# A change to a kernel

A Trainium2 kernel in raw Bass. Each change is traced through the code before it is run; then its result is given, and at the end why.

## The inputs

From the reference program:

~~~python
kernel_name = 'mk_gnn_ffn_d4_gnn_r8_9f68f3'
~~~

The reference program's inputs, by name, type and shape:

~~~text
x: float32 [2500, 256]
src: int32 [80000]
dst: int32 [80000]
L0_gnn_W_l: float32 [256, 256]
L0_gnn_W_r: float32 [256, 256]
L0_gnn_b_r: float32 [256]
L0_ffn_Wr: float32 [256, 8]
L0_ffn_br: float32 [8]
L0_ffn_W1: float32 [8, 256, 512]
L0_ffn_b1: float32 [8, 512]
L0_ffn_W2: float32 [8, 512, 256]
L0_ffn_b2: float32 [8, 256]
L0_ffn_gamma: float32 [256]
L0_ffn_beta: float32 [256]
L1_gnn_W: float32 [256, 256]
L1_gnn_b: float32 [256]
L1_gnn_gamma: float32 [256]
L1_gnn_beta: float32 [256]
L1_ffn_router_w1: float32 [256, 128]
L1_ffn_router_b1: float32 [128]
L1_ffn_router_w2: float32 [128, 6]
L1_ffn_router_b2: float32 [6]
L1_ffn_expert_w1: float32 [6, 256, 256]
L1_ffn_expert_b1: float32 [6, 256]
L1_ffn_expert_w2: float32 [6, 256, 256]
L1_ffn_expert_b2: float32 [6, 256]
L1_ffn_expert_w3: float32 [6, 256, 256]
L1_ffn_expert_b3: float32 [6, 256]
L2_gnn_W1: float32 [256, 1024]
L2_gnn_b1: float32 [1024]
L2_gnn_W2: float32 [1024, 256]
L2_gnn_b2: float32 [256]
L2_ffn_gamma: float32 [256]
L2_ffn_beta: float32 [256]
L2_ffn_Wr: float32 [256, 8]
L2_ffn_br: float32 [8]
L2_ffn_W1: float32 [8, 256, 512]
L2_ffn_b1: float32 [8, 512]
L2_ffn_W2: float32 [8, 512, 256]
L2_ffn_b2: float32 [8, 256]
L3_gnn_W: float32 [256, 64]
L3_gnn_Wl: float32 [4, 64]
L3_gnn_Wr: float32 [4, 64]
L3_gnn_b: float32 [64]
L3_ffn_Wr: float32 [256, 8]
L3_ffn_br: float32 [8]
L3_ffn_W1: float32 [8, 256, 256]
L3_ffn_b1: float32 [8, 256]
L3_ffn_g1: float32 [8, 256]
L3_ffn_be1: float32 [8, 256]
L3_ffn_m1: float32 [8, 256]
L3_ffn_v1: float32 [8, 256]
L3_ffn_W2: float32 [8, 256, 256]
L3_ffn_b2: float32 [8, 256]
L3_ffn_g2: float32 [8, 256]
L3_ffn_be2: float32 [8, 256]
L3_ffn_m2: float32 [8, 256]
L3_ffn_v2: float32 [8, 256]
L3_ffn_Wo: float32 [8, 256, 256]
L3_ffn_bo: float32 [8, 256]
~~~

## The kernel

This version passes the check below. Parts that the changes do not touch are left out, as marked.

~~~python
from contextlib import ExitStack
import concourse.bass as bass
from concourse import mybir
F32 = mybir.dt.float32
F32R = mybir.dt.float32r
F16 = mybir.dt.float16
I32 = mybir.dt.int32
ALU = mybir.AluOpType
ACT = mybir.ActivationFunctionType
AX = mybir.AxisListType
P = 128
N = 2500
D = 256
DK = D // P
NT = -(-N // P)
NP = NT * P
BLK = 512
NB = NP // BLK
TB = BLK // P
# ... lines 20 to 43 left out
ds = bass.ds
HEADS, DO = 4, 64
DA = DO + 1
PW = 4 * DA
class Steps:
    def __init__(self, eng, sem, base=0):
        self.eng, self.sem, self.n = eng, sem, base
    def step(self, ins):
        ins.then_inc(self.sem, 1)
        self.n = self.n + 1
    def join(self, ins):
        self.step(ins)
        self.eng.wait_ge(self.sem, self.n)
class Mem:
    pass
def rows(ap):
    return ap.rearrange("(k p) n -> p k n", p=P)
def per_partition(ap):
    return ap.rearrange("(k p) -> p k", p=P)
def phase_setup(nc, m, x, src, dst):
    sem = nc.alloc_semaphore
    main_in, tail_in, edges_in = sem("main_in"), sem("tail_in"), sem("edges_in")
    tail_zeroed, made, dve_own = sem("tail_zeroed"), sem("consts_made"), sem("setup_dve")
    turned, turned_rng, turned_row = sem("edges_turned"), sem("range_turned"), sem("range_row")
    full = N // P
    NH = NS // 2
# ... lines 70 to 87 left out
        def _(sp):
            sp.dma_start(edge_i[0:NG, 0, :], src.rearrange("(p e) -> p e", p=NG)).then_inc(edges_in, 16)
            sp.dma_start(edge_i[0:NG, 1, :], dst.rearrange("(p e) -> p e", p=NG)).then_inc(edges_in, 16)
            sp.dma_start(m.x[:, 0:full, :], x[0:full * P, :].rearrange("(t p) d -> p t d", p=P)).then_inc(main_in, 16)
            sp.wait_ge(tail_zeroed, 1)
            sp.dma_start(m.x[0:N - full * P, full, :], x[full * P:N, :]).then_inc(tail_in, 16)
            sp.wait_ge(main_in, 16)
            sp.wait_ge(tail_in, 16)
# ... lines 96 to 173 left out
        def _(act):
            act.wait_ge(made, 1)
            act.activation(m.spare_col[:, 0:1], m.ones[:, 0:1], ACT.Sqrt)
            act.wait_ge(turned, 2 * GC)
            for i in range(2):
                act.activation(m.edge_col[:, i, 0:NCOL, :].rearrange("p (g k) d -> p k g d", k=GC),
                               ps[:, 2 * i:2 * i + 2, :, :].rearrange("p b q n -> p (b q) n")[:, 0:GC, 0:NG].unsqueeze(3)
                               .to_broadcast([P, GC, NG, 2]), ACT.Copy)
# ... lines 182 to 210 left out
    sem = nc.alloc_semaphore
    dve_own, root, spread, diag, copied, topped, top_turned = (
        sem(f"deg_{s}") for s in ("dve", "root", "spread", "diag", "copied", "topped", "top_turned"))
    loaded, w_turned, w_copied = (sem(f"wturn_{s}") for s in ("loaded", "turned", "copied"))
    x_turned, x_copied = sem("x_turned"), sem("x_copied")
    consts, flagged, ranked, picked, numbered, indexed, fetched, kept, stored, written = (
        sem(f"spare_{s}") for s in ("consts", "flagged", "ranked", "picked", "numbered", "indexed", "fetched",
                                    "kept", "stored", "rows_written"))
# ... lines 219 to 243 left out
        def _(sp):
            for i, (w, _o) in enumerate(mats):
                sp.dma_start(w_in[:, i, :, :], rows(w)).then_inc(loaded, 16)
            for landed, count in all_stored:
                sp.wait_ge(landed, count)
            sp.sem_inc(written, 1)
            sp.wait_ge(kept, 1)
            sp.dma_start(m.A_high[NT - 1, first:P, :], low[first:P, 1, :]).then_inc(stored, 16)
            sp.wait_ge(stored, 16)
# ... lines 253 to 380 left out
    sem = nc.alloc_semaphore
# ... lines 382 to 572 left out
def phase_norm(nc, m, name, src, out, outT=None, gamma=None, beta=None, scale=None, finish=None, kept=None, twice=False):
    sem = nc.alloc_semaphore
    dve_own, want_root, root, rooted, normed, ready = (
        sem(f"{name}_{s}") for s in ("dve", "want_root", "root", "rooted", "normed", "ready"))
# ... lines 577 to 580 left out
    with (
        nc.sbuf_tensor(f"{name}_st", [P, NT, 6], F32) as st,
        nc.sbuf_tensor(f"{name}_mean", [P, NT], F32) as mean,
        nc.sbuf_tensor(f"{name}_var", [P, NT], F32) as var,
# ... lines 585 to 593 left out
        def _(sp):
            if gamma is not None:
                sp.dma_start(gb[:, 1, :], beta.partition_broadcast(P)).then_inc(affine_in, 16)
                sp.dma_start(gb[:, 0, :], gamma.partition_broadcast(P)).then_inc(affine_in, 16)
            if kept is not None:
                for b in range(NB):
                    sp.wait_ge(ready, (b + 1) * TB)
                    sp.dma_start(kept[b * BLK:(b + 1) * BLK, :].rearrange("(t p) d -> p t d", p=P),
                                 part(out, b)).then_inc(stored, 16)
                sp.wait_ge(stored, 16 * NB)
# ... lines 604 to 640 left out
        def _(pool):
            if shift_x:
                pool.wait_ge(affine_in, 32)
                for b in range(NB):
                    xv = part(m.x, b)
                    pool.tensor_tensor(xv, xv, gb[:, 1:2, :].to_broadcast([P, TB, D]), ALU.add).then_inc(shifted, 1)
# ... lines 647 to 675 left out
def phase_gather(nc, m, name, y, kind, w=None, w_self=None, bias=None, gamma=None, beta=None, kept=None):
    sem = nc.alloc_semaphore
# ... lines 678 to 682 left out
    with (
# ... lines 684 to 690 left out
        nc.sbuf_tensor(f"{name}_stat", [P, 2, 3, NT], F32) as stat,
# ... lines 692 to 694 left out
        nc.psum_tensor(f"{name}_lin", [P, TB, D], F32) as lin,
        nc.psum_tensor(f"{name}_lin2", [P, TB, D], F32) as lin2,
        nc.psum_tensor(f"{name}_nps", [P, DK, BLK], F32) as nps,
# ... lines 698 to 895 left out
def softmax_steps(own, dve, exp, lg, top, tmp, T, EX):
    def wide(a):
        return a.unsqueeze(2).to_broadcast([P, T, EX])
    own.join(dve.tensor_reduce(top, lg, AX.X, ALU.max))
    own.join(dve.tensor_tensor(lg, lg, wide(top), ALU.subtract))
    exp()
    own.join(dve.tensor_reduce(tmp, lg, AX.X, ALU.add))
    own.join(dve.reciprocal(tmp, tmp))
    own.join(dve.tensor_tensor(lg, lg, wide(tmp), ALU.mult))
# ... lines 905 to 922 left out
def top2_steps(own, dve, exp, lg, s, no, wd, T, EX):
    def wide(a):
        return a.unsqueeze(2).to_broadcast([P, T, EX])
    top2_picks(own, dve, lg, s, no, T, EX)
    top2_weights(own, dve, exp, s)
    own.join(dve.tensor_tensor(s.hot1, s.hot1, wide(s.w1), ALU.mult))
    own.join(dve.tensor_tensor(s.hot2, s.hot2, wide(s.w2), ALU.mult))
    own.join(dve.tensor_tensor(wd, s.hot1, s.hot2, ALU.add))
def weight_views(m, widths):
    flat, at, views = m.xn[:, :, :].rearrange("p t d -> p (t d)"), 0, []
    for w_in, w_out in zip([D] + widths, widths + [D]):
        size = 2 * (w_in // P) * w_out
# ... lines 935 to 1058 stand in the diff
    r.EX, r.RB, r.held, r.func, r.mats = EX, RB, held, func, mats
    r.NH = NH = len(widths)
    NL = NH + 1
    r.outs = outs = widths + [D]
    r.KT = KT = [w // P for w in [D] + widths]
    r.FT = FT = [w // P for w in widths]
# ... lines 1065 to 1071 left out
    loaded, dve_own, want_exp, exped, logits, pe_hid, act_hid, consts = (
        sem(f"{name}_{s}") for s in ("loaded", "dve", "want_exp", "exped", "logits", "pe_hid", "act_hid", "consts"))
    counted, ranked, hot_high, hot_part, hot_low, ordered, rows_in, bias_turned, known, bo_in = (
# ... lines 1075 to 1078 left out
    r.w_in = [[sem(f"{name}_w{i}_in{u}") for u in range(2)] for i in range(NL)]
    KR = 1 if kind == "mlp" else DK
# ... lines 1081 to 1086 left out
    with ExitStack() as ctx:
        sb = lambda n, shape, dt=F32: ctx.enter_context(nc.sbuf_tensor(f"{name}_{n}", shape, dt))
# ... lines 1089 to 1091 left out
        r.b_sb = [sb(f"b{i}", [P, EX, FT[i]]) for i in range(NH)]
        r.bo_sb = sb("bo", [P, EX, D])
        with ExitStack() as wctx:
# ... lines 1095 to 1098 left out
            with ExitStack() as rctx:
                rb = lambda n, shape, dt=F32: rctx.enter_context(nc.sbuf_tensor(f"{name}_{n}", shape, dt))
                b_rows = [rb(f"b_rows{i}", [EX * FT[i], P]) for i in range(NH)]
                wr_sb, br_sb = rb("wr", [P, KR, EX]), rb("br", [P, EX])
# ... lines 1103 to 1253 left out
                        def exp():
                            dve.sem_inc(want_exp, 1)
                            asked[0] += 1
                            dve.wait_ge(exped, asked[0])
# ... lines 1258 to 1316 left out
def routed_blocks(nc, m, name, r):
    sem = nc.alloc_semaphore
    EX, RT, RB, NBK, NH, FT, KT = r.EX, r.RT, r.RB, r.NBK, r.NH, r.FT, r.KT
    XB, YB = 4, 2
# ... lines 1321 to 1323 left out
    PARTS = ((0, 0), (0, 1), (1, 0))
# ... lines 1325 to 1342 left out
    with ExitStack() as ctx:
        sb = lambda n, shape, dt=F32: ctx.enter_context(nc.sbuf_tensor(f"{name}_{n}", shape, dt))
# ... lines 1345 to 1348 left out
        tps = ctx.enter_context(nc.psum_tensor(f"{name}_tps", [P, TPB, DK, RB], F32))
        h_ps = [ctx.enter_context(nc.psum_tensor(f"{name}_hps{i}", [P, FT[i], BLK], F32)) for i in range(NH)]
        y_ps = ctx.enter_context(nc.psum_tensor(f"{name}_yps", [P, 2, BLK // D, D], F32))
        with nc.Block() as block:
            @block.sync
            def _(sp):
                def weights(i, b):
                    if b + 2 < NBK:
                        sp.wait_ge(w_low[i], b + 1)
                        r.load_weights(sp, b + 2, i)
                stages(weights, nothing, nothing, nothing)
# ... lines 1360 to 1480 left out
def routed_sum(nc, m, name, pair_w, pair_y):
    sem = nc.alloc_semaphore
# ... lines 1483 to 1485 left out
    with nc.sbuf_tensor(f"{name}_pairs", [P, 2, NT, D], F32) as pairs, nc.Block() as block:
        @block.sync
        def _(sp):
            for b in range(NB):
                whole = min(TB, N // P - b * TB)
                for u in range(2):
                    row = u * NP + b * BLK
                    sp.dma_start(pairs[:, u, b * TB:b * TB + whole, :],
                                 pair_y[row:row + whole * P, :].rearrange("(t p) d -> p t d", p=P)).then_inc(got[b], 16)
                    if whole < TB:
                        row += whole * P
                        sp.dma_start(pairs[0:first, u, NT - 1, :], pair_y[row:row + first, :]).then_inc(got[b], 16)
        @block.vector
        def _(dve):
            own = Steps(dve, own_sem)
            for b in range(NB):
                dve.wait_ge(got[b], 64 if b == NB - 1 else 32)
                for u in range(2):
                    for t in range(b * TB, (b + 1) * TB):
                        R = first if t == NT - 1 else P
                        ins = dve.scalar_tensor_tensor(m.x[0:R, t, :], pairs[0:R, u, t, :], pair_w[0:R, u, t:t + 1],
                                                       m.x[0:R, t, :], ALU.mult, ALU.add)
# ... lines 1508 to 1515 stand in the diff
    KT = [DK] + FT
    NL = NH + 1
    YC, HC = TB + 1, FT[-1] + 1
    w_in = [sem(f"{name}_w_in{u}") for u in range(2)]
# ... lines 1520 to 1526 stand in the diff
    h_low = [sem(f"{name}_h{i}_low") for i in range(NH)]
    if picked:
        RX, wr, br, bout = picked
# ... lines 1530 to 1535 stand in the diff
        xT_flat = m.xT[:, :, :].rearrange("p k n -> p (k n)")
        w_sb, h_sb, h_at = weight_views(m, widths), [], 0
        for i in range(NH):
# ... lines 1539 to 1541 left out
        b_sb = [sb(f"b{i}", [P, 2, 2, FT[i]]) for i in range(NH)]
# ... lines 1543 to 1545 left out
        PARTS = ((0, 0), (0, 1), (1, 0))
        if picked:
            r = Mem()
            wr_sb, br_sb = sb("wr", [P, DK, RX]), sb("br", [P, RX])
            lg, wd, mean = sb("lg", [P, 1, RX]), sb("wd", [P, 1, RX]), sb("mean", [P, DK])
            spare = m.xn[:, :, :].rearrange("p t d -> p (t d)")[:, NT * D - 1024:]
            bo_sb, mean_w, w_row = spare[:, 0:D], spare[:, D:2 * D].rearrange("p (k n) -> p k n", k=DK), spare[:, 2 * D:2 * D + P]
# ... lines 1553 to 1558 stand in the diff
            v_rows = [sb(f"vr{i}", [EX * FT[i], 5, P]) for i in range(NH)]
            v_sb = [sb(f"v{i}", [P, 5, EX * FT[i]]) for i in range(NH)]
            kept = [nc.dram_tensor(f"{name}_kept{i}", (P, 2, EX * FT[i]), F32, kind="Internal").ap() for i in range(NH)]
        h_ps = [ctx.enter_context(nc.psum_tensor(f"{name}_hps{i}", [P, FT[i], BLK], F32)) for i in range(NH)]
        y_ps = ctx.enter_context(nc.psum_tensor(f"{name}_yps", [P, TB, BLK], F32))
        block = ctx.enter_context(nc.Block())
        per_pair = 2 * NB
        pairs = EX // 2
        def load_pair(eng, e2):
            for u in range(2):
                e = e2 * 2 + u
                if picked:
# ... lines 1571 to 1586 stand in the diff
            for i in range(lo, hi):
                eng.tensor_tensor(w_parts[i][1][:, u, :, :], w_sb[i][:, u, :, :], w_parts[i][0][:, u, :, :].bitcast(F32),
                                  ALU.subtract).then_inc(w_low[u], 1)
        @block.sync
        def _(sp):
            if picked:
                sp.dma_start(wr_sb[:, :, :], rows(wr)).then_inc(r_loaded, 16)
# ... lines 1594 to 1608 stand in the diff
        @block.gpsimd
        def _(pool):
            low_weights(pool, 0, 0, first_low)
            low_weights(pool, 0, 1, 0)
            if pairs > 1:
                with pool.Fori(1, pairs) as e2:
                    for u in range(2):
                        low_weights(pool, e2, u, 0)
        @block.tensor
        def _(pe):
            def layer0(e2, v):
                u, b = v // NB, v % NB
                n = e2 * per_pair + v
                if b == 0:
                    pe.wait_ge(w_low[u], (e2 + 1) * NL)
# ... lines 1624 to 1645 left out
            def last(e2, v):
# ... lines 1647 to 1649 left out
                for q in range(TB):
                    tokens = min(P, width(b) - q * P)
# ... lines 1652 to 1658 left out
            def pair(e2, more):
                for v in range(per_pair):
                    if NH == 2:
                        layer1(e2, v)
                    if v + 1 < per_pair:
                        layer0(e2, v + 1)
# ... lines 1665 to 1670 stand in the diff
                    R = EX * FT[i]
                    for j in range(5):
                        pe.transpose(y_ps[:, i, j * R:(j + 1) * R], v_rows[i][:, j, :], m.ident[0:R, 0:R]).then_inc(bn_root, 1)
                pe.wait_ge(bn_dve, 1)
            if picked:
                logits, mix = y_ps[:, 0, D:D + RX], y_ps[:, 2, D:2 * D]
                pe.wait_ge(r_loaded, 48)
# ... lines 1678 to 1681 left out
                pe.wait_ge(w_ready, 1)
                pe.transpose(y_ps[0:RX, 1, D:D + P], wd[:, 0, :], m.ident[:, :]).then_inc(r_pe, 1)
                pe.wait_ge(w_turned, 1)
                pe.matmul(mix, w_row[0:RX, :], bo_sb[0:RX, :], start=True, stop=True).then_inc(mixed, 1)
            pe.sem_inc(y_mm, YC)
# ... lines 1687 to 1692 stand in the diff
            pair(pairs - 1, False)
        @block.scalar
# ... lines 1695 to 1704 stand in the diff
                if i == NH - 1:
                    act.wait_ge(y_mm, n * TB + (YC - TB))
# ... lines 1707 to 1713 stand in the diff
                    scale = 1.0 if bn is None else b_sb[i][:, u, 1, f:f + 1]
                    act.wait_ge(h_low[i], n * FT[i] + (f + 1))
                    w = width(b)
                    act.activation(h_sb[i][:, f, 0:w], h_ps[i][:, f, 0:w], func, bias=bias, scale=scale)
# ... lines 1718 to 1724 stand in the diff
                cut = slice(b * BLK, (b + 1) * BLK)
                act.activation(x_parts[0][:, :, cut], m.xT[:, :, cut], ACT.Copy).then_inc(x_high, 1)
            def pair(e2, more):
# ... lines 1728 to 1738 left out
            if picked:
                act.activation(x_parts[0][:, 1, 0:N], m.xT[:, 1, 0:N], ACT.Copy, accum_out=mean[:, 1:2]).then_inc(x_high, 1)
                act.activation(x_parts[0][:, 0, 0:N], m.xT[:, 0, 0:N], ACT.Copy).then_inc(x_high, 1)
                for i, ap in enumerate((lg[:, :, :], lg[:, :, :], r.d)):
                    act.wait_ge(want_exp, i + 1)
# ... lines 1744 to 1753 stand in the diff
                with act.Fori(0, pairs - 1) as e2:
                    pair(e2, True)
            pair(pairs - 1, False)
        @block.vector
        def _(dve):
            if not picked:
                dve.sem_inc(y_add, TB)
# ... lines 1761 to 1784 stand in the diff
                def exp():
                    dve.sem_inc(want_exp, 1)
                    asked[0] += 1
                    dve.wait_ge(exped, asked[0])
                L, no = lg[:, :, :], m.expert_no[:, 0:1, 0:RX]
# ... lines 1790 to 1792 left out
                dve.tensor_copy(mean_w[:, :, :], mean[:, :].unsqueeze(2).to_broadcast([P, DK, P])).then_inc(mean_in, 1)
                dve.wait_ge(r_loaded, 48)
# ... lines 1795 to 1806 left out
                dve.sem_inc(picks_made, 1)
                top2_weights(r_own, dve, exp, r)
                r_own.step(dve.tensor_tensor(r.hot1, r.hot1, r.w1.unsqueeze(2).to_broadcast([P, 1, RX]), ALU.mult))
                r_own.step(dve.tensor_copy(m.pair_w[:, 0:1], r.w1))
                r_own.step(dve.tensor_copy(m.pair_w[:, 1:2], r.w2))
# ... lines 1812 to 1825 stand in the diff
                for b in range(NB):
                    v = dest[:, b * TB:(b + 1) * TB, :]
                    dve.tensor_tensor(v, v, y_ps[:, 2, D:2 * D].unsqueeze(1).to_broadcast([P, TB, D]), ALU.add)
                dve.sem_inc(y_add, TB)
            def low(i, e2, v):
                n = e2 * per_pair + v
                for f in range(FT[i]):
                    dve.wait_ge(h_act[i], (n + 1) * FT[i] + (f + 1))
                    w = width(v % NB)
                    dve.tensor_tensor(h_parts[i][1][:, v % 2, f, 0:w], h_sb[i][:, f, 0:w],
                                      h_parts[i][0][:, v % 2, f, 0:w].bitcast(F32), ALU.subtract).then_inc(h_low[i], 1)
            def pair(e2, more):
                for v in range(per_pair):
# ... lines 1839 to 1844 left out
                    elif more:
                        low(0, e2 + 1, 0)
                    for q in range(TB):
                        t = b * TB + q
                        dve.wait_ge(y_mm, n * TB + (q + 1 + YC))
# ... lines 1850 to 1862 stand in the diff
            pair(pairs - 1, False)
def phase_add_row(nc, m, name, row):
    sem = nc.alloc_semaphore
    row_in = sem(f"{name}_in")
    with nc.sbuf_tensor(f"{name}_row", [P, D], F32) as r, nc.Block() as block:
        @block.sync
        def _(sp):
            sp.dma_start(r[:, :], row.partition_broadcast(P)).then_inc(row_in, 16)
        @block.vector
        def _(dve):
            dve.wait_ge(row_in, 16)
            dve.tensor_tensor(m.x[:, :, :], m.x[:, :, :], r[:, :].unsqueeze(1).to_broadcast([P, NT, D]), ALU.add)
def phase_attention(nc, m, W, Wl, Wr, b):
    H = HEADS
    GRP = 2
    IT = H // GRP * NB
    QN = NT // 4
    RING, ARING, PARTS = 13, 4, 4
    first = N - (NT - 1) * P
    CAP = EXP_TOP - 3.0
    sem = nc.alloc_semaphore
    w_in, xl_mm, xl_out, el_mm, el_out, el_kept, xl_done, own_sem, consts = (
        sem(f"att_{n}") for n in ("w_in", "xl_mm", "xl_out", "el_mm", "el_out", "el_kept", "xl_done", "dve", "consts"))
    peaks, peaks_turned, peak_diag, peak_mm, picked, placed, spare_mm, ask, told = (
# ... lines 1887 to 1889 left out
    masked, used, plain_a, used_plain, evicted, acc_read, fin_done, exp_done, tail = (
        sem(f"att_{n}") for n in ("masked", "mask_used", "plain_a", "plain_used", "evicted", "acc_read", "fin",
                                  "exp", "tail"))
    a_in = [sem(f"att_a_in{i}") for i in range(4)]
    el_in = [sem(f"att_el_in{i}") for i in range(2)]
    with ExitStack() as ctx:
        def sb(n, shape, dt=F32):
            return ctx.enter_context(nc.sbuf_tensor(f"att_{n}", shape, dt))
        w_sb = sb("w", [P, DK, DO])
# ... lines 1899 to 1903 left out
        bias = sb("bias", [P, DO])
        acc = sb("acc", [P, max(2 * TB * (GRP + 1) * PW, NT * (2 * DA + H + DA + max(P, 2 * DA)))])
        plain = sb("plain", [P, ARING, BLK], F32R)
        S = sb("masked", [P, RING, BLK], F32R)
        o, fin, neg = sb("o", [P, TB, GRP, DA]), sb("fin", [P, TB, GRP, DO]), sb("neg", [P, TB, GRP, DO])
        rs = sb("rs", [P, 2, TB, GRP])
        ps = ctx.enter_context(nc.psum_tensor("att_ps", [P, 8, BLK], F32))
        xl_parts = sb("xl_parts", [P, NT, H, PW], F32R)
        X = [xl_parts[:, :, g * GRP:(g + 1) * GRP, :] for g in range(H // GRP)]
# ... lines 1913 to 2054 left out
                def low(i):
                    dve.wait_ge(high_done, i + 1)
                    xh = X[i // 2 // GRP][:, :, i // 2 % GRP, :]
                    own.step(dve.tensor_tensor(xh[:, :, DA:2 * DA], part[i % PARTS], xh[:, :, 0:DA], ALU.subtract))
                    lows.append(own.n)
# ... lines 2060 to 2065 left out
        with nc.Block() as block:
            @block.sync
            def _(sp):
                for it in range(1, IT):
                    for i in range(4):
                        seen = (i + 1) * QN
                        sp.wait_ge(masked, (it - 1) * GRP * NT + (GRP - 1) * NT + seen)
                        sp.wait_ge(plain_a, (it - 1) * NT + seen)
                        counts(sp, it, i)
                    if it + 1 < IT:
                        sp.wait_ge(masked, it * GRP * NT)
                        lines(sp, it + 1)
# ... lines 2078 to 2145 left out
            def _(act):
# ... lines 2147 to 2155 left out
                def exps(it):
                    act.wait_ge(fin_done, it + 1)
                    act.activation(neg[:, :, :, :], fin[:, :, :, :], ACT.Exp).then_inc(exp_done, 1)
                for it in range(IT):
                    for t in range(NT):
                        n = it * NT + t
                        act.wait_ge(a_in[t // QN], 16 * (it + 1))
                        if n >= ARING:
                            act.wait_ge(used_plain, n - ARING + 1)
                        act.activation(plain[:, n % ARING, :], A[:, t, :], ACT.Copy).then_inc(plain_a, 1)
# ... lines 2166 to 2168 left out
                    if it:
                        exps(it - 1)
                    for u in range(1, GRP):
                        evict(it, u)
                evict(IT - 1, GRP)
# ... lines 2174 to 2200 stand in the diff
    with nc.Block() as block:
        @block.sync
        def _(sp):
            sp.dma_start(out[0:full * P, :].rearrange("(t p) d -> p t d", p=P), m.x[:, 0:full, :]).then_inc(stored, 16)
            sp.dma_start(out[full * P:N, :], m.x[0:N - full * P, full, :]).then_inc(stored, 16)
            sp.wait_ge(stored, 32)
def program(nc, i, out, upto=99):
# ... lines 2208 to 2211 left out
    with ExitStack() as ctx:
        def sb(name, shape, dt=F32):
            return ctx.enter_context(nc.sbuf_tensor(name, shape, dt))
        m.x = sb("x_tok", [P, NT, D])
        m.xT = sb("x_feat", [P, DK, NP])
        m.ident, m.ones = sb("ident", [P, P]), sb("ones", [P, P])
        m.zeros16, m.half16 = sb("zeros16", [P, P], F16), sb("half16", [P, P], F16)
        m.expert_no = sb("expert_no", [P, NT, 8])
# ... lines 2220 to 2228 left out
        m.wd = sb("route_w", [P, NT, 8])
# ... lines 2230 to 2237 left out
        m.wl, m.wr, m.wg = (turned.enter_context(nc.sbuf_tensor(n, [P, DK, D], F32)) for n in ("wl_t", "wr_t", "wg_t"))
# ... lines 2239 to 2254 left out
        mats3 = expert_mats(i["L3_ffn_W1"], i["L3_ffn_W2"], i["L3_ffn_Wo"])
        phases = [
# ... lines 2257 to 2259 left out
            lambda: phase_experts(nc, m, "e0", 2, ACT.Gelu, [FH], expert_mats(i["L0_ffn_W1"], i["L0_ffn_W2"]),
                                  expert_bias(i["L0_ffn_b1"]), m.o,
                                  picked=(8, i["L0_ffn_Wr"], i["L0_ffn_br"], i["L0_ffn_b2"])),
# ... lines 2263 to 2277 left out
            lambda: phase_norm(nc, m, "n8", m.x, m.o, m.xT, gamma=i["L2_ffn_gamma"], beta=i["L2_ffn_beta"], kept=m.xn_rows,
                               twice=True),
            lambda: without_tiles("e3", phase_routed, "e3", "top", 8, i["L2_ffn_Wr"], i["L2_ffn_br"], [FH],
                                  [i["L2_ffn_W1"], i["L2_ffn_W2"]], [i["L2_ffn_b1"]], i["L2_ffn_b2"], ACT.Gelu, BLK // 2, True),
# ... lines 2282 to 2292 stand in the diff
            if phase is drop_turned:
                phase()
                continue
# ... lines 2296 to 2313 left out
~~~

## The check

Each version is built for the chip and then run in the instruction-level simulator with its race detector on. The run must end, and the outputs must be finite and agree with the reference within bounds. A version can fail by a data race, a semaphore race, a deadlock, NaN or inf, wrong values, a read of memory that it has not written, or a refusal by the build. The simulator fills memory that was never written with NaN and refuses most reads of bytes that still belong to an earlier tile.

## Change 1, to the kernel above

~~~diff
--- before.py
+++ after.py
@@ -935,124 +935,6 @@
         views.append(flat[:, at:at + size].rearrange("p (u k n) -> p u k n", u=2, k=w_in // P))
         at += size
     return views
-def phase_route(nc, m, name, kind, EX, wr, br, bout, dest, base, wr1=None, br1=None, ahead=None):
-    sem = nc.alloc_semaphore
-    T = NT
-    loaded, dve_own, act_own, want_exp, exped, pe_own, pe_hid, act_hid, w_ready, mixed, added, w_turned = (
-        sem(f"{name}_{s}") for s in ("loaded", "dve", "act", "want_exp", "exped", "pe", "pe_hid", "act_hid",
-                                     "w_ready", "mixed", "added", "w_turned"))
-    ahead_in = sem(f"{name}_ahead_in")
-    KR = 1 if kind == "mlp" else DK
-    s = Mem()
-    with ExitStack() as ctx:
-        sb = lambda n, shape, dt=F32: ctx.enter_context(nc.sbuf_tensor(f"{name}_{n}", shape, dt))
-        wr_sb = sb("wr", [P, KR, EX])
-        br_sb = sb("br", [P, EX])
-        bo_sb = sb("bo", [P, D])
-        lg = sb("lg", [P, T, EX])
-        s.m1, s.i1, s.m2, s.i2, s.d, s.w1, s.w2, s.tmp = (
-            sb(n, [P, T])[:, :] for n in ("m1", "i1", "m2", "i2", "d", "w1", "w2", "tmp"))
-        s.hot1, s.hot2, s.rest = (sb(n, [P, T, EX])[:, :, :] for n in ("hot1", "hot2", "rest"))
-        wT = sb("wT", [P, NT, P])
-        w1_sb = sb("w_hid", [P, DK, P])
-        b1_sb = sb("b_hid", [P, 1])
-        hid = sb("hid", [P, NP]) if kind == "mlp" else None
-        psl = ctx.enter_context(nc.psum_tensor(f"{name}_psl", [P, NT, EX], F32))
-        psh = ctx.enter_context(nc.psum_tensor(f"{name}_psh", [P, 2, BLK], F32))
-        pst = ctx.enter_context(nc.psum_tensor(f"{name}_pst", [P, 2, TB, P], F32))
-        psm = ctx.enter_context(nc.psum_tensor(f"{name}_psm", [P, 2, BLK], F32))
-        block = ctx.enter_context(nc.Block())
-        nload = 5 if kind == "mlp" else 3
-        no = m.expert_no[:, 0:T, 0:EX]
-        @block.sync
-        def _(sp):
-            sp.dma_start(wr_sb[:, :, :], rows(wr)).then_inc(loaded, 16)
-            sp.dma_start(br_sb[:, :], br.partition_broadcast(P)).then_inc(loaded, 16)
-            sp.dma_start(bo_sb[0:EX, :], bout).then_inc(loaded, 16)
-            if kind == "mlp":
-                sp.dma_start(w1_sb[:, :, :], rows(wr1)).then_inc(loaded, 16)
-                sp.dma_start(b1_sb[:, :], per_partition(br1), allow_slow_non_contiguous=True).then_inc(loaded, 16)
-            if ahead is not None:
-                widths, mats = ahead
-                for view, w in zip(weight_views(m, widths), mats):
-                    sp.dma_start(view[:, 0, :, :], w(0)).then_inc(ahead_in, 16)
-                sp.wait_ge(ahead_in, 16 * len(mats))
-        @block.tensor
-        def _(pe):
-            pe.wait_ge(loaded, 16 * nload)
-            if kind == "mlp":
-                for b in range(NB):
-                    if b >= 2:
-                        pe.wait_ge(act_hid, b - 1)
-                    for k in range(DK):
-                        mm = pe.matmul(psh[:, b % 2, :], w1_sb[:, k, :], m.xT[:, k, b * BLK:(b + 1) * BLK],
-                                       start=(k == 0), stop=(k == DK - 1))
-                    mm.then_inc(pe_hid, 1)
-                for t in range(NT):
-                    pe.wait_ge(act_hid, t // TB + 1)
-                    mm = pe.matmul(psl[:, t, :], hid[:, t * P:(t + 1) * P], wr_sb[:, 0, :], start=True, stop=True)
-                mm.then_inc(pe_own, 1)
-            else:
-                for t in range(NT):
-                    for k in range(DK):
-                        mm = pe.matmul(psl[:, t, :], m.xT[:, k, t * P:(t + 1) * P], wr_sb[:, k, :],
-                                       start=(k == 0), stop=(k == DK - 1))
-                mm.then_inc(pe_own, 1)
-            pe.wait_ge(w_ready, 1)
-            for b in range(NB):
-                if b >= 2:
-                    pe.wait_ge(w_turned, b - 1)
-                for q in range(TB):
-                    mm = pe.transpose(pst[0:EX, b % 2, q, :], m.wd[:, b * TB + q, 0:EX], m.ident[:, :])
-                mm.then_inc(pe_own, 1)
-            for c in range(NT // 2):
-                pe.wait_ge(w_turned, 2 * c // TB + 1)
-                if c >= 2:
-                    pe.wait_ge(added, c - 1)
-                for i in range(2):
-                    mm = pe.matmul(psm[:, c % 2, i * D:(i + 1) * D], wT[0:EX, 2 * c + i, :], bo_sb[0:EX, :],
-                                   start=True, stop=True)
-                mm.then_inc(mixed, 1)
-        @block.scalar
-        def _(act):
-            if kind == "mlp":
-                act.wait_ge(loaded, 16 * nload)
-                for b in range(NB):
-                    act.wait_ge(pe_hid, b + 1)
-                    act.activation(hid[:, b * BLK:(b + 1) * BLK], psh[:, b % 2, :], ACT.Relu,
-                                   bias=b1_sb[:, 0:1]).then_inc(act_hid, 1)
-            exps = {"mlp": [lg, s.d], "top": [s.d], "dense": [lg]}[kind]
-            for i, what in enumerate(exps):
-                ap = what if what is s.d else lg[:, :, :]
-                act.wait_ge(want_exp, i + 1)
-                act.activation(ap, ap, ACT.Exp).then_inc(exped, 1)
-            for b in range(NB):
-                act.wait_ge(pe_own, 1 + b + 1)
-                act.activation(wT[0:EX, b * TB:(b + 1) * TB, :], pst[0:EX, b % 2, :, :], ACT.Copy).then_inc(w_turned, 1)
-        @block.vector
-        def _(dve):
-            own = Steps(dve, dve_own)
-            asked = [0]
-            def exp():
-                dve.sem_inc(want_exp, 1)
-                asked[0] += 1
-                dve.wait_ge(exped, asked[0])
-            L = lg[:, :, :]
-            dve.wait_ge(loaded, 16 * nload)
-            dve.wait_ge(pe_own, 1)
-            own.join(dve.tensor_tensor(L, psl[:, 0:T, :], br_sb[:, :].unsqueeze(1).to_broadcast([P, T, EX]), ALU.add))
-            if kind != "top":
-                softmax_steps(own, dve, exp, L, s.m1, s.tmp, T, EX)
-            wd = m.wd[:, 0:T, 0:EX]
-            if kind == "dense":
-                own.join(dve.tensor_copy(wd, L))
-            else:
-                top2_steps(own, dve, exp, L, s, no, wd, T, EX)
-            dve.sem_inc(w_ready, 1)
-            for c in range(NT // 2):
-                dve.wait_ge(mixed, c + 1)
-                dve.tensor_tensor(dest[:, 2 * c:2 * c + 2, :], psm[:, c % 2, :].rearrange("p (t d) -> p t d", t=2),
-                                  base[:, 2 * c:2 * c + 2, :], ALU.add).then_inc(added, 1)
 def phase_routed(nc, m, name, kind, EX, wr, br, widths, mats, biases, bout, func, RB, held, wr1=None, br1=None):
     sem = nc.alloc_semaphore
     r = Mem()
@@ -1508,8 +1390,7 @@
                         own.step(ins)
                     if u == 0:
                         dve.wait_ge(own_sem, own.n)
-def phase_experts(nc, m, name, EX, func, widths, mats, biases, dest, weight=None, picked=False, bn=None,
-                  loaded=False):
+def phase_experts(nc, m, name, EX, func, widths, mats, biases, dest, picked=False, bn=None, dense=None):
     sem = nc.alloc_semaphore
     NH = len(widths)
     FT = [w // P for w in widths]
@@ -1520,7 +1401,7 @@
     h_mm = [sem(f"{name}_h{i}_mm") for i in range(NH)]
     h_act = [sem(f"{name}_h{i}_act") for i in range(NH)]
     y_mm, y_add, bn_in, bn_dve, bn_root = (sem(f"{name}_{s}") for s in ("y_mm", "y_add", "bn_in", "bn_dve", "bn_root"))
-    nload = NL + NH
+    b_in = [sem(f"{name}_b_in{u}") for u in range(2)]
     bn_kept = sem(f"{name}_bn_kept")
     x_high, x_low = sem(f"{name}_x_high"), sem(f"{name}_x_low")
     w_high, w_low = ([sem(f"{name}_{s}{u}") for u in range(2)] for s in ("w_high", "w_low"))
@@ -1530,6 +1411,11 @@
         r_loaded, r_dve, r_pe, want_exp, exped, mean_in, w_ready, w_turned, mixed, picks_made = (
             sem(f"{name}_{s}") for s in ("r_loaded", "r_dve", "r_pe", "want_exp", "exped", "mean_in", "w_ready", "w_turned",
                                          "mixed", "picks_made"))
+    if dense:
+        wr, br, bout = dense
+        r_loaded, r_dve, logits_made, want_exp, exped, w_ready, wt_made, w_turned, mixed, added, bo_in = (
+            sem(f"{name}_{s}") for s in ("r_loaded", "r_dve", "logits", "want_exp", "exped", "w_ready", "wt_made", "w_turned",
+                                         "mixed", "added", "bo_in"))
     with ExitStack() as ctx:
         sb = lambda n, shape, dt=F32: ctx.enter_context(nc.sbuf_tensor(f"{name}_{n}", shape, dt))
         outs = widths + [D]
@@ -1553,6 +1439,10 @@
             r.m1, r.i1, r.m2, r.i2, r.d, r.w1, r.w2, r.tmp = (
                 sb(n, [P, 1])[:, :] for n in ("m1", "i1", "m2", "i2", "d", "rw1", "rw2", "tmp"))
             r.hot1, r.hot2, r.rest = (sb(n, [P, 1, RX])[:, :, :] for n in ("hot1", "hot2", "rest"))
+        if dense:
+            wr_sb, br_sb, bo_sb = sb("wr", [P, DK, EX]), sb("br", [P, EX]), sb("bo", [P, D])
+            lg, top, tmp = sb("lg", [P, NT, EX]), sb("top", [P, NT]), sb("tmp", [P, NT])
+            wT = m.o[:, :, :].rearrange("p t d -> p (t d)")[0:EX, 0:NP].rearrange("p (t n) -> p t n", t=NT)
         def width(b):
             return min(BLK, N - b * BLK)
         if bn is not None:
@@ -1571,16 +1461,14 @@
                     e = eng.value_load(m.picks[0:1, u:u + 1], min_val=0, max_val=RX - 1)
                 if not isinstance(e2, int) or e2:
                     eng.wait_ge(y_mm, (e - 1) * (NB * TB) + YC)
-                if loaded and isinstance(e, int) and e == 0:
-                    eng.sem_inc(w_in[0], 16 * NL)
-                else:
-                    for i in range(NL):
-                        eng.dma_start(w_sb[i][:, u, :, :], mats[i](e)).then_inc(w_in[u], 16)
-                for i in range(NH):
-                    if bn is None:
-                        eng.dma_start(b_sb[i][:, u, 0, :], biases[i](e), allow_slow_non_contiguous=True).then_inc(w_in[u], 16)
-                    else:
-                        eng.dma_start(b_sb[i][:, u, :, :], kept[i][:, :, ds(e * FT[i], FT[i])]).then_inc(w_in[u], 16)
+                for i in range(NL):
+                    eng.dma_start(w_sb[i][:, u, :, :], mats[i](e)).then_inc(w_in[u], 16)
+                if bn is None:
+                    for i in range(NH):
+                        eng.dma_start(b_sb[i][:, u, 0, :], biases[i](e), allow_slow_non_contiguous=True).then_inc(b_in[u], 16)
+                elif not isinstance(e2, int):
+                    for i in range(NH):
+                        eng.dma_start(b_sb[i][:, u, :, :], kept[i][:, :, ds(e * FT[i], FT[i])]).then_inc(b_in[u], 16)
         first_low = 1
         def low_weights(eng, e2, u, lo, hi=NL):
             eng.wait_ge(w_high[u], e2 * NL + hi)
@@ -1594,15 +1482,24 @@
                 sp.dma_start(br_sb[:, :], br.partition_broadcast(P)).then_inc(r_loaded, 16)
                 sp.dma_start(bo_sb[0:RX, :], bout).then_inc(r_loaded, 16)
                 sp.wait_ge(picks_made, 1)
+            if dense:
+                sp.dma_start(wr_sb[:, :, :], rows(wr)).then_inc(r_loaded, 16)
+                sp.dma_start(br_sb[:, :], br.partition_broadcast(P)).then_inc(r_loaded, 16)
+            load_pair(sp, 0)
             if bn is not None:
                 for i in range(NH):
                     for j, v in enumerate((biases[i],) + bn[i]):
                         sp.dma_start(v_rows[i][:, j, :], v.rearrange("e (f p) -> (e f) p", p=P)).then_inc(bn_in, 16)
+            if dense:
+                sp.dma_start(bo_sb[0:EX, :], bout).then_inc(bo_in, 16)
+            if bn is not None:
                 sp.wait_ge(bn_dve, 3)
+                for u in range(2):
+                    for i in range(NH):
+                        sp.dma_start(b_sb[i][:, u, :, :], v_sb[i][:, 0:2, u * FT[i]:(u + 1) * FT[i]]).then_inc(b_in[u], 16)
                 for i in range(NH):
                     sp.dma_start(kept[i], v_sb[i][:, 0:2, :]).then_inc(bn_kept, 16)
                 sp.wait_ge(bn_kept, 16 * NH)
-            load_pair(sp, 0)
             if pairs > 1:
                 with sp.Fori(1, pairs) as e2:
                     load_pair(sp, e2)
@@ -1665,6 +1562,13 @@
                     elif more:
                         layer0(e2 + 1, 0)
                     last(e2, v)
+            if dense:
+                pe.wait_ge(r_loaded, 32)
+                for t in range(NT):
+                    for k in range(DK):
+                        mm = pe.matmul(y_ps[:, 0, D + t * EX:D + (t + 1) * EX], m.xT[:, k, t * P:(t + 1) * P], wr_sb[:, k, :],
+                                       start=(k == 0), stop=(k == DK - 1))
+                mm.then_inc(logits_made, 1)
             if bn is not None:
                 pe.wait_ge(bn_in, 16 * 5 * NH)
                 for i in range(NH):
@@ -1687,6 +1591,25 @@
             if NH == 2:
                 pe.sem_inc(h_mm[1], HC)
             layer0(0, 0)
+            if dense:
+                pe.wait_ge(w_ready, 1)
+                for b in range(NB):
+                    if b >= 2:
+                        pe.wait_ge(w_turned, b - 1)
+                    for q in range(TB):
+                        half = y_ps[0:EX, b % 2 * 2 + q // 2, D + q % 2 * P:D + (q % 2 + 1) * P]
+                        mm = pe.transpose(half, m.wd[:, b * TB + q, 0:EX], m.ident[:, :])
+                    mm.then_inc(wt_made, 1)
+                pe.wait_ge(bo_in, 16)
+                for c in range(NT // 2):
+                    pe.wait_ge(w_turned, 2 * c // TB + 1)
+                    if c >= 2:
+                        pe.wait_ge(added, c - 1)
+                    for i in range(2):
+                        mm = pe.matmul(h_ps[1][:, c % 2, i * D:(i + 1) * D], wT[:, 2 * c + i, :], bo_sb[0:EX, :],
+                                       start=True, stop=True)
+                    mm.then_inc(mixed, 1)
+                pe.wait_ge(added, NT // 2)
             if pairs > 1:
                 with pe.Fori(0, pairs - 1) as e2:
                     pair(e2, True)
@@ -1695,10 +1618,6 @@
         def _(act):
             for i in range(NH):
                 act.sem_inc(h_act[i], FT[i])
-            if bn is not None:
-                act.wait_ge(bn_dve, 2)
-                for i in range(NH):
-                    act.activation(v_sb[i][:, 4, :], v_sb[i][:, 4, :], ACT.Sqrt).then_inc(bn_root, 1)
             def hidden(i, e2, v):
                 u, b = v // NB, v % NB
                 n = e2 * per_pair + v
@@ -1707,7 +1626,7 @@
                 else:
                     act.wait_ge(h_mm[i + 1], n * FT[i + 1] + (HC - FT[i + 1]))
                 if b == 0:
-                    act.wait_ge(w_in[u], (e2 + 1) * (16 * nload))
+                    act.wait_ge(b_in[u], (e2 + 1) * (16 * NH))
                 for f in range(FT[i]):
                     act.wait_ge(h_mm[i], n * FT[i] + (f + 1 + (HC if i else 0)))
                     bias = b_sb[i][:, u, 0, f:f + 1]
@@ -1718,7 +1637,7 @@
                     act.activation(h_parts[i][0][:, v % 2, f, 0:w], h_ps[i][:, f, 0:w], func, bias=bias,
                                    scale=scale).then_inc(h_act[i], 1)
             def high_weights(e2, u):
-                act.wait_ge(w_in[u], (e2 + 1) * (16 * nload))
+                act.wait_ge(w_in[u], (e2 + 1) * (16 * NL))
                 for i in range(NL):
                     act.activation(w_parts[i][0][:, u, :, :], w_sb[i][:, u, :, :], ACT.Copy).then_inc(w_high[u], 1)
             def high_x(b):
@@ -1744,10 +1663,23 @@
                     act.activation(ap, ap, ACT.Exp).then_inc(exped, 1)
                 act.wait_ge(r_pe, 2)
                 act.activation(w_row[0:RX, :], y_ps[0:RX, 1, D:D + P], ACT.Copy).then_inc(w_turned, 1)
+            if not picked:
+                high_x(0)
             high_weights(0, 0)
             if not picked:
+                for b in range(1, NB):
+                    high_x(b)
+            if bn is not None:
+                act.wait_ge(bn_dve, 2)
+                for i in range(NH):
+                    act.activation(v_sb[i][:, 4, :], v_sb[i][:, 4, :], ACT.Sqrt).then_inc(bn_root, 1)
+            if dense:
+                act.wait_ge(want_exp, 1)
+                act.activation(lg[:, :, :], lg[:, :, :], ACT.Exp).then_inc(exped, 1)
                 for b in range(NB):
-                    high_x(b)
+                    act.wait_ge(wt_made, b + 1)
+                    act.activation(wT[:, b * TB:(b + 1) * TB, :].rearrange("p (a i) n -> p a (i n)", a=2),
+                                   y_ps[0:EX, b % 2 * 2:b % 2 * 2 + 2, D:2 * D], ACT.Copy).then_inc(w_turned, 1)
             act.wait_ge(x_low, NB)
             hidden(0, 0, 0)
             if pairs > 1:
@@ -1761,24 +1693,6 @@
             for i in range(NH):
                 dve.sem_inc(h_low[i], FT[i])
             own = Steps(dve, sem(f"{name}_dve"))
-            if bn is not None:
-                dve.wait_ge(bn_root, 5 * NH)
-                for i in range(NH):
-                    R = EX * FT[i]
-                    own.join(dve.tensor_copy(v_sb[i][:, :, :].rearrange("p j r -> p (j r)"), y_ps[:, i, 0:5 * R]))
-                dve.sem_inc(bn_dve, 1)
-                for i in range(NH):
-                    own.join(dve.tensor_scalar(v_sb[i][:, 4, :], v_sb[i][:, 4, :], 1e-3, None, ALU.add))
-                dve.sem_inc(bn_dve, 1)
-                dve.wait_ge(bn_root, 6 * NH)
-                for i in range(NH):
-                    b_, g_, be_, mu_, sd = (v_sb[i][:, j, :] for j in range(5))
-                    own.join(dve.reciprocal(sd, sd))
-                    own.join(dve.tensor_tensor(g_, g_, sd, ALU.mult))
-                    own.join(dve.tensor_tensor(b_, b_, mu_, ALU.subtract))
-                    own.join(dve.tensor_tensor(b_, b_, g_, ALU.mult))
-                    own.join(dve.tensor_tensor(b_, b_, be_, ALU.add))
-                dve.sem_inc(bn_dve, 1)
             if picked:
                 r_own = Steps(dve, r_dve)
                 asked = [0]
@@ -1812,14 +1726,47 @@
                 r_own.join(dve.tensor_tensor(r.hot2, r.hot2, r.w2.unsqueeze(2).to_broadcast([P, 1, RX]), ALU.mult))
                 dve.tensor_tensor(wd[:, :, :], r.hot1, r.hot2, ALU.add).then_inc(w_ready, 1)
                 dve.wait_ge(x_high, 2)
-            else:
-                low_weights(dve, 0, 0, 0, first_low)
-            for b in range(NB):
+            def x_rest(b):
                 cut = slice(b * BLK, b * BLK + (width(b) if picked else BLK))
                 if not picked:
                     dve.wait_ge(x_high, b + 1)
                 dve.tensor_tensor(x_parts[1][:, :, cut], m.xT[:, :, cut], x_parts[0][:, :, cut].bitcast(F32),
                                   ALU.subtract).then_inc(x_low, 1)
+            if not picked:
+                x_rest(0)
+                low_weights(dve, 0, 0, 0, first_low)
+            if bn is not None:
+                dve.wait_ge(bn_root, 5 * NH)
+                for i in range(NH):
+                    R = EX * FT[i]
+                    own.join(dve.tensor_copy(v_sb[i][:, :, :].rearrange("p j r -> p (j r)"), y_ps[:, i, 0:5 * R]))
+                dve.sem_inc(bn_dve, 1)
+                for i in range(NH):
+                    own.join(dve.tensor_scalar(v_sb[i][:, 4, :], v_sb[i][:, 4, :], 1e-3, None, ALU.add))
+                dve.sem_inc(bn_dve, 1)
+                dve.wait_ge(bn_root, 6 * NH)
+                for i in range(NH):
+                    b_, g_, be_, mu_, sd = (v_sb[i][:, j, :] for j in range(5))
+                    own.join(dve.reciprocal(sd, sd))
+                    own.join(dve.tensor_tensor(g_, g_, sd, ALU.mult))
+                    own.join(dve.tensor_tensor(b_, b_, mu_, ALU.subtract))
+                    own.join(dve.tensor_tensor(b_, b_, g_, ALU.mult))
+                    own.join(dve.tensor_tensor(b_, b_, be_, ALU.add))
+                dve.sem_inc(bn_dve, 1)
+            if dense:
+                L = lg[:, :, :]
+                r_own = Steps(dve, r_dve)
+                def exp():
+                    dve.sem_inc(want_exp, 1)
+                    dve.wait_ge(exped, 1)
+                dve.wait_ge(r_loaded, 32)
+                dve.wait_ge(logits_made, 1)
+                r_own.join(dve.tensor_tensor(L, y_ps[:, 0, D:D + NT * EX].rearrange("p (t e) -> p t e", e=EX),
+                                             br_sb[:, :].unsqueeze(1).to_broadcast([P, NT, EX]), ALU.add))
+                softmax_steps(r_own, dve, exp, L, top[:, :], tmp[:, :], NT, EX)
+                dve.tensor_copy(m.wd[:, :, :], L).then_inc(w_ready, 1)
+            for b in range(0 if picked else 1, NB):
+                x_rest(b)
             if picked:
                 low_weights(dve, 0, 0, 0, first_low)
                 dve.wait_ge(mixed, 1)
@@ -1850,13 +1797,21 @@
                         tokens = min(P, width(b) - q * P)
                         if picked:
                             w = m.pair_w[0:tokens, u:u + 1]
-                        elif weight is None:
+                        elif dense:
+                            w = m.wd[0:tokens, t, ds(e2 * 2 + u, 1)]
+                        else:
                             w = m.ones[0:tokens, 0:1]
-                        else:
-                            w = weight[0:tokens, t, ds(e2 * 2 + u, 1)]
                         dve.scalar_tensor_tensor(dest[0:tokens, t, :], y_ps[0:tokens, q, 0:D], w, dest[0:tokens, t, :], ALU.mult,
                                                  ALU.add).then_inc(y_add, 1)
-            low(0, 0, 0)
+            if not dense:
+                low(0, 0, 0)
+            else:
+                for c in range(NT // 2):
+                    if c == NB:
+                        low(0, 0, 0)
+                    dve.wait_ge(mixed, c + 1)
+                    v = dest[:, 2 * c:2 * c + 2, :]
+                    dve.tensor_tensor(v, h_ps[1][:, c % 2, :].rearrange("p (t d) -> p t d", t=2), v, ALU.add).then_inc(added, 1)
             if pairs > 1:
                 with dve.Fori(0, pairs - 1) as e2:
                     pair(e2, True)
@@ -2174,27 +2129,34 @@
                 exps(IT - 1)
             @block.tensor
             def _(pe):
+                def product(it, u, t):
+                    n = it * (GRP + 1) + u
+                    if n >= 2 and t == 0:
+                        pe.wait_ge(evicted, n - 1)
+                    if u == 0:
+                        k = it * NT + t
+                        pe.wait_ge(plain_a, k + 1)
+                        side, done = plain[:, k % ARING, :], used_plain
+                        moving = X[it // NB][:, t, :, 2 * DA:4 * DA]
+                    else:
+                        k = it * GRP * NT + (u - 1) * NT + t
+                        pe.wait_ge(masked, k + 1)
+                        side, done = S[:, k % RING, :], used
+                        moving = X[it // NB][:, t, u - 1, :]
+                    for q in range(TB):
+                        mm = pe.matmul(ps[:, n % 2 * TB + q, 0:PW], side[:, q * P:(q + 1) * P], moving,
+                                       start=(t == 0), stop=(t == NT - 1))
+                    mm.then_inc(done, 1)
+                LEAD = 4
                 for it in range(IT):
-                    g = it // NB
-                    for u in range(GRP + 1):
-                        n = it * (GRP + 1) + u
-                        if n >= 2:
-                            pe.wait_ge(evicted, n - 1)
+                    for t in range(NT + LEAD):
+                        if t < NT:
+                            product(it, 0, t)
+                        if t >= LEAD:
+                            product(it, 1, t - LEAD)
+                    for u in range(2, GRP + 1):
                         for t in range(NT):
-                            if u == 0:
-                                k = it * NT + t
-                                pe.wait_ge(plain_a, k + 1)
-                                side, done = plain[:, k % ARING, :], used_plain
-                                moving = X[g][:, t, :, 2 * DA:4 * DA]
-                            else:
-                                k = it * GRP * NT + (u - 1) * NT + t
-                                pe.wait_ge(masked, k + 1)
-                                side, done = S[:, k % RING, :], used
-                                moving = X[g][:, t, u - 1, :]
-                            for q in range(TB):
-                                mm = pe.matmul(ps[:, n % 2 * TB + q, 0:PW], side[:, q * P:(q + 1) * P], moving,
-                                               start=(t == 0), stop=(t == NT - 1))
-                            mm.then_inc(done, 1)
+                            product(it, u, t)
 def phase_store(nc, m, out):
     stored = nc.alloc_semaphore("stored")
     full = N // P
@@ -2282,11 +2244,9 @@
             lambda: phase_norm(nc, m, "n9", m.x, m.xn, m.xT),
             lambda: without_tiles("a3", phase_attention, i["L3_gnn_W"], i["L3_gnn_Wl"], i["L3_gnn_Wr"], i["L3_gnn_b"]),
             lambda: phase_norm(nc, m, "n10", m.x, m.xn, m.xT),
-            lambda: phase_route(nc, m, "r3", "dense", 8, i["L3_ffn_Wr"], i["L3_ffn_br"], i["L3_ffn_bo"], m.x, m.x,
-                                ahead=([256, 256], mats3)),
             lambda: phase_experts(nc, m, "e4", 8, ACT.Relu, [256, 256],
                                   mats3,
-                                  [i["L3_ffn_b1"], i["L3_ffn_b2"]], m.x, weight=m.wd, loaded=True,
+                                  [i["L3_ffn_b1"], i["L3_ffn_b2"]], m.x, dense=(i["L3_ffn_Wr"], i["L3_ffn_br"], i["L3_ffn_bo"]),
                                   bn=[tuple(i[f"L3_ffn_{v}{n}"] for v in ("g", "be", "m", "v")) for n in (1, 2)]),
         ]
         for phase in phases[:upto]:
~~~

### Trace

1. Hunks in order.
- `phase_route` is deleted. It held the router, wT, mixed bias and `ahead` weight loads.
- `phase_experts` loses `weight`/`loaded` and gains `dense`. `b_in[u]` replaces the bias share of `w_in[u]`, and eleven dense semaphores are added.
- New SBUF tiles are wr, br, bo, lg, top, tmp. `wT` is a view of `m.o`.
- `load_pair` and the SP stream: weights go first, batch-norm vectors next, and the first pair's `b_sb` comes from `v_sb`.
- PE: logits go into `y_ps` bank 0, transposes into `y_ps`, and the mix into `h_ps[1]`.
- ACT: new order, an Exp and the wT copies.
- DVE: `x_rest`, moved batch-norm steps, softmax, and adds into `dest`.
- Attention PE: u=0 and u=1 interleave with `LEAD = 4`.
- The e4 call passes `dense=`.

2. Does splitting the load counts leave a wait short or early? For e4, NL=3 and NH=2. `w_in[u]` gets 48 per pair and `high_weights` waits `(e2 + 1) * (16 * NL)`, which is 48, 96, and 192 for the last pair. `b_in[u]` gets 32 per pair. Pair 0 takes it from `v_sb[i][:, 0:2, u * FT[i]:(u + 1) * FT[i]]`, since `elif not isinstance(e2, int)` skips `kept`; pairs 1 to 3 take it from `kept`. Pair 1 loads only after `y_mm >= (e - 1) * (NB * TB) + YC`, that is, expert e-2 is finished, which followed ACT's wait on the previous count. No later increment can fill an earlier wait. For e0 (NL=2, NH=1, one pair) the counts are 32 and 16. They match.

3. Are the first biases right and written? `v_sb` columns are e*FT+f, so the slices for u=0 and 1 are experts 0 and 1. SP issues them after `sp.wait_ge(bn_dve, 3)`, and every batch-norm DVE step before that increment is joined. The `kept` stores only read `v_sb`, and `bn_kept` is awaited before any `kept` load.

4. PSUM bank 0. Logits occupy columns 256 to 415 (20 times 8), and batch-norm transposes use columns 0 to 79 of banks 0 and 1. Both are PE writes in program order. DVE reads bank 0 only after `bn_root` 10, while PE is held at `bn_dve` 1. Then DVE reads the logits. Can PE write bank 0 then? `layer0(0, 0)` goes to `h_ps[0]`, and the transposes wait `w_ready`, which the copy after the softmax raises. Each logits group is closed before the next `start=True`; the Trainium skill's PSUM page says this clears bits and not data, so finished columns stay.

5. wT. Block b writes banks 0-1 for even b and 2-3 for odd b. b=2 waits `w_turned` 1, so ACT has read block 0; b=4 waits 3. Shapes: `y_ps[0:EX, 2 banks, 256]` is [8, 2, 256] and the wT view is [8, 2, 256]. The mix at c waits `2 * c // TB + 1`: c=0 waits 1, c=5 waits 3, c=9 waits 5. Hence all copies are complete before `last` writes `y_ps`. wT holds 2560 of the flat `m.o` columns; the lines allocating `m.o` are left out, though e0 and n8 write it as [P, NT, D].

6. The mix uses `h_ps[1][:, c % 2]`, two banks. c=2 waits `added` 1, and c=9 waits 8, meaning bank 1's c=7 was read. `pe.wait_ge(added, NT // 2)` keeps `layer1` off those banks. Total banks are 2+2+4 = 8. `bo_sb` is covered by `bo_in` 16, and wr and br by `r_loaded` 32.

7. Is there a cycle in e4? DVE's order is x_rest(0), low weights, batch norm, softmax, x_rest(1..4), then the mix adds. ACT's order is high_x(0), weights, high_x(1..4), Sqrt after `bn_dve` 2, Exp, five wT copies, `x_low` 5, hidden. x_rest(0) needs high_x(0); low weights need `w_high`, fed by loads SP issues first; batch norm needs Sqrt, which needs nothing later. PE's `layer0(0, 0)` needs `w_low[0]` 3, from DVE and Pool. `low(0, 0, 0)` at c=5 needs hidden, which needs five wT copies; PE's transposes do not wait for `added`. This closes without a cycle. The printed part of `layer0` suffices: whichever `x_low` count its left-out lines ask for, DVE reaches it without layer0's result.

8. Same-engine DVE hazards. `m.wd` is written with `w_ready`, and DVE reads it as a scalar only after `y_mm`, which follows PE's wait on `w_ready`. The `dest` adds carry `added`; PE awaits 10 before `last`, so `y_mm` orders the pair's update of `m.x` after them. Softmax steps are joined, and Exp lies between `want_exp` and `exped`. If h_sb lies in `m.xT`, ACT writes it only after `wt_made` 5 and `x_low` 5, past the logits and x_rest reads.

9. Attention. For it=0, n=0 uses banks 0-3 and n=1 banks 4-7, so the two open accumulations are disjoint. For it=1, n=3 waits `evicted` 2 and n=4 waits 3. Ring indices and the `used`/`used_plain` counts keep their order within each kind.

10. Could n=4 block for ever? Before it, PE has consumed plain t=0..4 of it=1, so `used_plain` is 25, and ACT may write up to n=28, t=8. `evict(0, GRP)` must be issued by ACT no later than after t=8. Its place is in left-out lines 2166-2168, just before `exps(it - 1)`; the middle of the DVE stream is left out too. An eviction after all 20 copies would close a cycle, but nothing printed places it there. At it=0 n=1 has no eviction wait, and masks proceed through a 13-slot ring.

11. SBUF growth is 64+32+1024+640+80+80, about 1.9 KiB, while the route phase's larger tiles vanish; the total cannot be formed. The new matmuls write PSUM within one bank and Pool touches no PSUM.

12. Weighing: every printed access is ordered. The riskiest new access is the u=1 product's start beside u=0, bounded by `pe.wait_ge(evicted, n - 1)` and opposite bank halves. The remaining doubt is a hang if the unseen eviction comes late, along with the life of `m.o`. The forecast is a pass.

Verdict before the run: it passes the check (chance of passing: 77 in 100).

### Result

The version passed the check.

## Why change 1 passed

A near version failed with a semaphore race:

~~~text
SemaphoreRace: SP (I-31144) increments semaphore 122:e4_r_loaded from 32 to 48 and is not ordered after PE (I-31233)'s wait for it >= 32, which can be met by SP (I-31126) (incremented it to 16), SP (I-31127) (incremented it to 32) and also by SP (I-31127) (incremented it to 32) and this update: on hardware the wait may pass after either.
~~~

From that version to this one:

~~~diff
--- before.py
+++ after.py
@@ -1414,7 +1414,7 @@
     if dense:
         wr, br, bout = dense
-        r_loaded, r_dve, logits_made, want_exp, exped, w_ready, wt_made, w_turned, mixed, added = (
+        r_loaded, r_dve, logits_made, want_exp, exped, w_ready, wt_made, w_turned, mixed, added, bo_in = (
             sem(f"{name}_{s}") for s in ("r_loaded", "r_dve", "logits", "want_exp", "exped", "w_ready", "wt_made", "w_turned",
-                                         "mixed", "added"))
+                                         "mixed", "added", "bo_in"))
     with ExitStack() as ctx:
         sb = lambda n, shape, dt=F32: ctx.enter_context(nc.sbuf_tensor(f"{name}_{n}", shape, dt))
@@ -1492,5 +1492,5 @@
                         sp.dma_start(v_rows[i][:, j, :], v.rearrange("e (f p) -> (e f) p", p=P)).then_inc(bn_in, 16)
             if dense:
-                sp.dma_start(bo_sb[0:EX, :], bout).then_inc(r_loaded, 16)
+                sp.dma_start(bo_sb[0:EX, :], bout).then_inc(bo_in, 16)
             if bn is not None:
                 sp.wait_ge(bn_dve, 3)
@@ -1601,5 +1601,5 @@
                         mm = pe.transpose(half, m.wd[:, b * TB + q, 0:EX], m.ident[:, :])
                     mm.then_inc(wt_made, 1)
-                pe.wait_ge(r_loaded, 48)
+                pe.wait_ge(bo_in, 16)
                 for c in range(NT // 2):
                     pe.wait_ge(w_turned, 2 * c // TB + 1)
~~~

The pass could most easily have broken at the dense loads. SP issues `wr_sb` and `br_sb` on `r_loaded`, 16 each, and later `bo_sb`. PE takes the logits after `pe.wait_ge(r_loaded, 32)`, long before it needs `bo_sb`.

In the near version the third load also raised `r_loaded`. The message names that step, from 32 to 48, as not ordered after PE's wait for 32. A DMA's 16 arrive in parts, not all at once, so part of the third load's count could stand in for a missing part of the first two, and the logits could read unlanded weights. The DMA page of the Trainium skill gives this rule for two DMAs in flight on one semaphore; the message reports the same case. The harm on a chip follows from that page and is not run.

This version keeps it right with `.then_inc(bo_in, 16)` and `pe.wait_ge(bo_in, 16)`. `r_loaded` then totals exactly 32, so 32 means both loads have landed, and `bo_in` has one load whose full 16 PE awaits before the mix matmuls. The same property holds for `b_in[u]` and `w_in[u]`, whose next loads follow a `y_mm` wait.

The trace in hindsight. Step 6 touched the deciding place: "`bo_sb` is covered by `bo_in` 16, and wr and br by `r_loaded` 32". The counts are right, but it did not say why sharing one semaphore would fail, and step 12 ranked the attention interleave as riskiest instead.

Step 7 is false in "fed by loads SP issues first": for e4 the `wr` and `br` loads precede `load_pair(sp, 0)`. SP waits for nothing between them, so the no-cycle finding stands.

Steps 5 and 10 rested on left-out lines, the life of `m.o` and where `evict(0, GRP)` stands. The simulator's pass settles both for this check; the chip is not run.

To carry over. When a load is added or moved later on a semaphore that an earlier wait tests for a partial total, check that every later DMA's increment is ordered after that wait or after the increments that the wait counts; a semaphore of its own removes the doubt.
